# The closing sums: reloading the expert rows, adding them to the attention and residual accumulator, and storing the output

A Trainium2 kernel in raw Bass, reviewed for correctness before it was run.

## The reference

~~~python
import numpy as np
import jax
import jax.numpy as jnp
def _softmax(x, axis=-1):
    return jax.nn.softmax(x, axis=axis)
def _gelu(x):
    return jax.nn.gelu(x, approximate=True)
def _silu(x):
    return jax.nn.silu(x)
def _sigmoid(x):
    return jax.nn.sigmoid(x)
def _layernorm(x, axis=-1, eps=1e-05):
    m = jnp.mean(x, axis=axis, keepdims=True)
    v = jnp.var(x, axis=axis, keepdims=True)
    return (x - m) / jnp.sqrt(v + eps)
def _scatter_add(tgt, idx, src, axis=0):
    return tgt.at[idx].add(src)
def _segment_sum(src, seg, n):
    return jax.ops.segment_sum(src, seg, n)
kernel_name = 'mk_prb_d1_jaxref_r8_7ed714'
def setup_inputs(seed: int=0):
    np.random.seed(seed)
    _w = jnp.asarray
    def _L0_attn_setup():
        import jax, jax.numpy as jnp
        import numpy as np
        DIM = 128
        KV_DIM = 128
        WINDOW_SIZE = 64
        B, S = (2, 256)
        def _sliding_window_attention(m, q_w, q_b, k_w, k_b, v_w, v_b, window_size):
            Bsz, Seq, D = m.shape
            q = m @ q_w + q_b
            k = m @ k_w + k_b
            v = m @ v_w + v_b
            half = window_size // 2
            offsets = jnp.arange(-half, half + 1)
            idx = jnp.arange(Seq)[:, None] + offsets[None, :]
            valid = (idx >= 0) & (idx < Seq)
            idx_c = jnp.clip(idx, 0, Seq - 1)
            k_band = k[:, idx_c]
            v_band = v[:, idx_c]
            scale = 1.0 / jnp.sqrt(jnp.float32(D))
            scores = jnp.einsum('bsd,bswd->bsw', q, k_band) * scale
            scores = jnp.where(valid[None, :, :], scores, -jnp.inf)
            weights = jax.nn.softmax(scores, axis=-1)
            return jnp.einsum('bsw,bswd->bsd', weights, v_band)
        key = jax.random.key(seed)
        ks = jax.random.split(key, 12)
        w_scale = 1.0 / np.sqrt(DIM)
        return {'x': jax.random.normal(ks[0], (B, S, DIM), dtype=jnp.float32), 'nm_w1': jax.random.normal(ks[1], (DIM, KV_DIM), dtype=jnp.float32) * w_scale, 'nm_b1': jnp.zeros((KV_DIM,), dtype=jnp.float32), 'nm_w2': jax.random.normal(ks[2], (KV_DIM, DIM), dtype=jnp.float32) * w_scale, 'nm_b2': jnp.zeros((DIM,), dtype=jnp.float32), 'q_w': jax.random.normal(ks[3], (DIM, DIM), dtype=jnp.float32) * w_scale, 'q_b': jnp.zeros((DIM,), dtype=jnp.float32), 'k_w': jax.random.normal(ks[4], (DIM, DIM), dtype=jnp.float32) * w_scale, 'k_b': jnp.zeros((DIM,), dtype=jnp.float32), 'v_w': jax.random.normal(ks[5], (DIM, DIM), dtype=jnp.float32) * w_scale, 'v_b': jnp.zeros((DIM,), dtype=jnp.float32)}
    _L0_attn_in = _L0_attn_setup()
    def _L0_ffn_setup():
        import jax, jax.numpy as jnp
        import numpy as np
        B, S, H, F, E, K = (4, 512, 128, 512, 8, 2)
        LN_EPS = 1e-05
        key = jax.random.key(seed)
        kx, kr, k1, k2 = jax.random.split(key, 4)
        x = jax.random.normal(kx, (B, S, H), dtype=jnp.float32)
        gamma = jnp.ones((H,), jnp.float32)
        beta = jnp.zeros((H,), jnp.float32)
        Wr = jax.random.normal(kr, (H, E), jnp.float32) * 0.02
        br = jnp.zeros((E,), jnp.float32)
        W1 = jax.random.normal(k1, (E, H, F), jnp.float32) * (1.0 / np.sqrt(H))
        b1 = jnp.zeros((E, F), jnp.float32)
        W2 = jax.random.normal(k2, (E, F, H), jnp.float32) * (1.0 / np.sqrt(F))
        b2 = jnp.zeros((E, H), jnp.float32)
        return {'x': x, 'gamma': gamma, 'beta': beta, 'Wr': Wr, 'br': br, 'W1': W1, 'b1': b1, 'W2': W2, 'b2': b2}
    _L0_ffn_in = _L0_ffn_setup()
    _d = {'L0_attn_x': _L0_attn_in['x'], 'L0_attn_nm_w1': _L0_attn_in['nm_w1'], 'L0_attn_nm_b1': _L0_attn_in['nm_b1'], 'L0_attn_nm_w2': _L0_attn_in['nm_w2'], 'L0_attn_nm_b2': _L0_attn_in['nm_b2'], 'L0_attn_q_w': _L0_attn_in['q_w'], 'L0_attn_q_b': _L0_attn_in['q_b'], 'L0_attn_k_w': _L0_attn_in['k_w'], 'L0_attn_k_b': _L0_attn_in['k_b'], 'L0_attn_v_w': _L0_attn_in['v_w'], 'L0_attn_v_b': _L0_attn_in['v_b'], 'L0_ffn_gamma': _L0_ffn_in['gamma'], 'L0_ffn_beta': _L0_ffn_in['beta'], 'L0_ffn_Wr': _L0_ffn_in['Wr'], 'L0_ffn_br': _L0_ffn_in['br'], 'L0_ffn_W1': _L0_ffn_in['W1'], 'L0_ffn_b1': _L0_ffn_in['b1'], 'L0_ffn_W2': _L0_ffn_in['W2'], 'L0_ffn_b2': _L0_ffn_in['b2']}
    _x0 = _d['L0_attn_x']
    _d['L0_attn_x'] = jax.random.normal(jax.random.fold_in(jax.random.key(seed), 1), (4, 512, 128), dtype=_x0.dtype)
    del _x0
    return _d
def reference(L0_attn_x, L0_attn_nm_w1, L0_attn_nm_b1, L0_attn_nm_w2, L0_attn_nm_b2, L0_attn_q_w, L0_attn_q_b, L0_attn_k_w, L0_attn_k_b, L0_attn_v_w, L0_attn_v_b, L0_ffn_gamma, L0_ffn_beta, L0_ffn_Wr, L0_ffn_br, L0_ffn_W1, L0_ffn_b1, L0_ffn_W2, L0_ffn_b2):
    def _L0_attn_ref(x, nm_w1, nm_b1, nm_w2, nm_b2, q_w, q_b, k_w, k_b, v_w, v_b):
        import jax, jax.numpy as jnp
        import numpy as np
        DIM = 128
        KV_DIM = 128
        WINDOW_SIZE = 64
        B, S = (2, 256)
        def _sliding_window_attention(m, q_w, q_b, k_w, k_b, v_w, v_b, window_size):
            Bsz, Seq, D = m.shape
            q = m @ q_w + q_b
            k = m @ k_w + k_b
            v = m @ v_w + v_b
            half = window_size // 2
            offsets = jnp.arange(-half, half + 1)
            idx = jnp.arange(Seq)[:, None] + offsets[None, :]
            valid = (idx >= 0) & (idx < Seq)
            idx_c = jnp.clip(idx, 0, Seq - 1)
            k_band = k[:, idx_c]
            v_band = v[:, idx_c]
            scale = 1.0 / jnp.sqrt(jnp.float32(D))
            scores = jnp.einsum('bsd,bswd->bsw', q, k_band) * scale
            scores = jnp.where(valid[None, :, :], scores, -jnp.inf)
            weights = jax.nn.softmax(scores, axis=-1)
            return jnp.einsum('bsw,bswd->bsd', weights, v_band)
        h = jax.nn.relu(x @ nm_w1 + nm_b1)
        m = h @ nm_w2 + nm_b2
        return _sliding_window_attention(m, q_w, q_b, k_w, k_b, v_w, v_b, WINDOW_SIZE)
    def _L0_ffn_ref(x, gamma, beta, Wr, br, W1, b1, W2, b2):
        import jax, jax.numpy as jnp
        import numpy as np
        B, S, H, F, E, K = (4, 512, 128, 512, 8, 2)
        LN_EPS = 1e-05
        residual = x
        mu = jnp.mean(x, axis=-1, keepdims=True)
        var = jnp.var(x, axis=-1, keepdims=True)
        xn = (x - mu) * jax.lax.rsqrt(var + LN_EPS) * gamma + beta
        probs = jax.nn.softmax(xn @ Wr + br, axis=-1)
        scores, idx = jax.lax.top_k(probs, K)
        def expert_fn(w):
            W1_e, b1_e, W2_e, b2_e = w
            return jax.nn.relu(xn @ W1_e + b1_e) @ W2_e + b2_e
        full = jax.lax.map(expert_fn, (W1, b1, W2, b2))
        full = jnp.moveaxis(full, 0, 2)
        c = jnp.einsum('ef,efh->eh', jax.nn.relu(b1), W2) + b2
        c_total = c.sum(axis=0)
        sel_full = jnp.take_along_axis(full, idx[..., None], axis=2)
        c_sel = c[idx]
        output = jnp.sum(scores[..., None] * (sel_full - c_sel + c_total), axis=2)
        return residual + output
    x = L0_attn_x
    xn = _layernorm(x, axis=-1)
    x = x + _L0_attn_ref(xn, L0_attn_nm_w1, L0_attn_nm_b1, L0_attn_nm_w2, L0_attn_nm_b2, L0_attn_q_w, L0_attn_q_b, L0_attn_k_w, L0_attn_k_b, L0_attn_v_w, L0_attn_v_b) + _L0_ffn_ref(xn, L0_ffn_gamma, L0_ffn_beta, L0_ffn_Wr, L0_ffn_br, L0_ffn_W1, L0_ffn_b1, L0_ffn_W2, L0_ffn_b2)
    return x
_drawn_inputs = setup_inputs
def setup_inputs(seed=0):
    import zlib
    import numpy as np
    out = dict(_drawn_inputs(seed))
    spreads = {'L0_attn_nm_b1': (0.0, 0.406),
     'L0_attn_nm_b2': (0.0, 0.1),
     'L0_attn_q_b': (0.0, 0.8),
     'L0_attn_k_b': (0.0, 2.0),
     'L0_attn_v_b': (0.0, 0.1),
     'L0_ffn_gamma': (1.0, 0.2),
     'L0_ffn_beta': (0.0, 0.27),
     'L0_ffn_br': (0.0, 0.1),
     'L0_ffn_b1': (0.0, 0.273),
     'L0_ffn_b2': (0.0, 0.1)}
    factors = {'L0_attn_k_w': 2.724}
    for name, (base, spread) in spreads.items():
        noise = np.random.default_rng([zlib.crc32(name.encode()), seed]).standard_normal(out[name].shape)
        drawn = base * np.exp(spread * noise) if base else spread * noise
        out[name] = jnp.asarray(drawn.astype(out[name].dtype))
    for name, factor in factors.items():
        out[name] = (out[name] * factor).astype(out[name].dtype)
    return out
~~~

## The kernel before

This version passed the check below.

Parts that the change does not touch are left out, as marked.

~~~python
import concourse.bass as bass
from concourse import mybir
from contextlib import ExitStack
def build(nc, x, nm_w1, nm_b1, nm_w2, nm_b2, q_w, q_b, k_w, k_b, v_w, v_b,
          gamma, beta, Wr, br, W1, b1, W2, b2, out):
    f32 = mybir.dt.float32
    i32 = mybir.dt.int32
    u32 = mybir.dt.uint32
    bf16 = mybir.dt.bfloat16
    ALU = mybir.AluOpType
    ACT = mybir.ActivationFunctionType
    AX = mybir.AxisListType.X
    P = 128
    B, S, H = x.shape
    E, _, F = W1.shape
    K = 2
    N = B * S
    TB = S // P
    NT = N // P
    FC = F // P
    HALF = 32
    WIN = P + 2 * HALF
    CH = WIN - P
    PADK = (TB + 1) * P
    EPS = 1e-5
    SCALE = float(H) ** -0.5
    NEG = -1e30
    ROW = H + 2
    GATE, DEST = H, H + 1
    REG = N + P
    MAXBLK = (N * K - E) // P + E
    POOL_SUMS = (2, 3)
    NOWHERE = 1 << 20
    U = 3
    WARMUP = 40
    IT = MAXBLK // U
    WX = F + FC + H
    FA = 3
    assert H == P and TB == 4 and E % TB == 0 and MAXBLK == U * IT and N * K // P >= E
    xt = x.rearrange("b (t p) h -> p (b t) h", p=P)
    ot = out.rearrange("b (t p) h -> p (b t) h", p=P)
    disp = nc.dram_tensor("disp", [E * REG + P, ROW], f32, kind="Internal").ap()
    ysel = nc.dram_tensor("ysel", [K * N, H], f32, kind="Internal").ap()
    yt = ysel.rearrange("(k t p) h -> p k t h", k=K, p=P)
    ctx = ExitStack()
    with ctx:
        def sb(name, shape, dt=f32):
            return ctx.enter_context(nc.sbuf_tensor(name, shape, dt))
        def sem(name):
            return ctx.enter_context(nc.semaphore(name))
        ident = sb("ident", [P, P])
        upper = sb("upper", [P, P], bf16)
        ones = sb("ones", [P, P], bf16)
        ones_e = sb("ones_e", [P, P])
        minus_half = sb("minus_half", [P, TB])
        identb = sb("identb", [P, P], bf16)
        band = sb("band", [P, TB, WIN], bf16)
        iota_e = sb("iota_e", [P, E])
        region = sb("region", [P, E])
        iota_j = sb("iota_j", [1, MAXBLK])
        iota_128 = sb("iota_128", [1, NT])
        one_row = sb("one_row", [1, E])
        warm = sb("warm", [1, 1])
        padrow = sb("padrow", [P, ROW])
        w1_sb = sb("w1_sb", [H, H])
# ... lines 66 to 74 left out
        NROWS = E * FC + E + 6
# ... lines 76 to 131 left out
        pTb = sb("pTb", [CH, TB, P])
        acc = sb("acc", [P, NT, H])
        rb1 = sb("rb1", [P, E * FC])
        cw = sb("cw", [P, E, H])
# ... lines 136 to 144 left out
        ys = sb("ys", [P, MAXBLK, H])
        yk = sb("yk", [P, K, NT, H])
        bank = [ctx.enter_context(nc.psum_tensor(f"bank{i}", [P, 512], f32)) for i in range(8)]
        def tiles(i):
# ... lines 149 to 156 left out
        pTa_ps, pTb_ps = tiles(7), tiles(6)
        cw_ps = tiles(7)
        fold_ps = bank[0][:, 0:3 * H].rearrange("p (a c) -> p a c", a=3)
        kqb_ps = bank[1][:, 0:2]
        w2T_ps = bank[5][:, 0:H]
        vb_ps, b2_ps = bank[6][:, 0:H], bank[6][:, H:2 * H]
        sums_ps = bank[7][:, 2 * H:2 * H + 2 * E].rearrange("p (a e) -> p a e", a=2)
        cols_ps = bank[7][:, 0:NROWS]
        h_ps = [[tiles(i) for i in pair] for pair in ((0, 1), (2, 4), (5, 6))]
        xgT_ps = tiles(3)
        y_ps = tiles(7)
        x_in = [sem(f"x_in{b}") for b in range(B)]
        rows_in = sem("rows_in")
        b_in = sem("b_in")
        w1_in = sem("w1_in")
        w2_in = sem("w2_in")
        wr_in = sem("wr_in")
        br_in = sem("br_in")
        wa_in = sem("wa_in")
        vb_in = sem("vb_in")
        W1_in = sem("W1_in")
        W2_in = sem("W2_in")
        pads_out = sem("pads_out")
        sent = sem("sent")
        xg_in = [sem(f"xg_in{s}") for s in range(U)]
        y_out = sem("y_out")
        yk_in = [sem(f"yk_in{b}") for b in range(B)]
        stored = sem("stored")
        (consts, routing_consts, ident_ok, cols_t, cols_ok, stat1, var1, rstd1, xn_ok, stat2, var2, rstd2, nmr_ok, z_ok,
         wg_ok, xT_t, xnT_ok, shift_ok, logit_t, scaled_ok, lg_ok, best_ok, rel_ok, erel_ok, esum_ok, einv_ok, gate_ok,
         idx_ok, idxf_ok, oh_ok, mask_ok, msum_ok, before_ok, rank_t, slot_ok, ohslot_ok, pos_ok,
         sums_t, sums_ok, w2T_t, w2T_ok, fold_t, fold_ok, kqb_t, kqb_ok, vb_ok, h1_t, h1_ok, k_t, k_ok, q_t, q_ok, v_t, v_ok,
         total_t, table, counts_ok, table_ok, s_t, nmax_ok, prob_ok, pT_t, pTa_ok, pTb_ok, pinv_ok,
         pv_t, acc_ok, res_ok, c_t, c_ok, cstep, d_ok,
         xgT_t, xgT_ok, meta_ok, w1b_ok, w1c_ok, h_t0, h_t1, h_act_ok, h_dve_ok, y_t, yd_ok, y_ok, sum_ok, out_ok,
         const_step, free_zero, one_ok, psum_ok) = [sem(n) for n in (
             "consts routing_consts ident_ok cols_t cols_ok stat1 var1 rstd1 xn_ok stat2 var2 rstd2 nmr_ok z_ok "
             "wg_ok xT_t xnT_ok shift_ok logit_t scaled_ok lg_ok best_ok rel_ok erel_ok esum_ok einv_ok gate_ok "
             "idx_ok idxf_ok oh_ok mask_ok msum_ok before_ok rank_t slot_ok ohslot_ok pos_ok "
             "sums_t sums_ok w2T_t w2T_ok fold_t fold_ok kqb_t kqb_ok vb_ok h1_t h1_ok k_t k_ok q_t q_ok v_t v_ok "
             "total_t table counts_ok table_ok s_t nmax_ok prob_ok pT_t pTa_ok pTb_ok pinv_ok "
             "pv_t acc_ok res_ok c_t c_ok cstep d_ok "
             "xgT_t xgT_ok meta_ok w1b_ok w1c_ok h_t0 h_t1 h_act_ok h_dve_ok y_t yd_ok y_ok sum_ok out_ok "
             "const_step free_zero one_ok psum_ok").split()]
        block = ctx.enter_context(nc.Block())
        def table_values(table_row, j, engine, top, count=U):
            return nc.values_load_multi_w_load_instructions(
                table_row[0:1, bass.ds(j, count)], engines=[engine], min_val=0, max_val=top,
                skip_runtime_bounds_check_because="starts and experts are clamped to top; a count is at most N")[1]
        @block.sync
        def _(sp):
            def load_x(b):
                sp.dma_start(x_sb[:, TB * b:TB * b + TB, :], xt[:, TB * b:TB * b + TB, :]).then_inc(x_in[b], 16)
            load_x(0)
            sp.dma_start(w1_sb[:, :], nm_w1).then_inc(w1_in, 16)
            sp.dma_start(wr_sb[:, :], Wr).then_inc(wr_in, 16)
            load_x(1)
            sp.dma_start(w2_sb[:, :], nm_w2).then_inc(w2_in, 16)
            for i, w in enumerate((k_w, q_w, v_w)):
                sp.dma_start(wkqv[:, i, :], w).then_inc(wa_in, 16)
            sp.dma_start(br_bc[:, :], br.partition_broadcast(P)).then_inc(br_in, 16)
            load_x(2)
            sp.dma_start(vb_bc[:, :], v_b.partition_broadcast(P)).then_inc(vb_in, 16)
            sp.dma_start(W2s[:, :, :, :], W2.rearrange("e (c p) h -> p e c h", p=P)).then_inc(W2_in, 16)
            load_x(3)
            sp.dma_start(W1x[:, :, 0:F], W1.rearrange("e h f -> h e f")).then_inc(W1_in, 16)
            sp.wait_ge(routing_consts, 1)
            sp.dma_start(disp[E * REG:E * REG + P, :], padrow[:, :]).then_inc(pads_out, 16)
            sp.wait_ge(counts_ok, 1)
            counts = [n for e in (0, E // 2) for n in table_values(count_i, e, mybir.EngineType.SP, N, E // 2)]
            for e in range(E):
                sp.dma_start(disp[bass.ds(counts[e] + e * REG, P), :], padrow[:, :]).then_inc(pads_out, 16)
            sp.wait_ge(pads_out, 16 * (E + 1))
            sp.wait_ge(sent, 16 * NT * K)
            def load_block(r, s):
                sp.dma_start(xg[:, s, :], disp[bass.ds(r, P), :]).then_inc(xg_in[s], 16)
            sp.wait_ge(table_ok, 1)
            starts = table_values(start_i, 0, mybir.EngineType.SP, E * REG)
            for s in range(U):
                load_block(starts[s], s)
            with sp.Fori(1, IT) as it:
                starts = table_values(start_i, U * it, mybir.EngineType.SP, E * REG)
                for s in range(U):
                    sp.wait_ge(xgT_t, U * it - U + s + 1)
                    sp.wait_ge(meta_ok, U * it - U + s + 1)
                    load_block(starts[s], s)
            sp.wait_ge(y_out, 16 * MAXBLK)
            for b in range(0, B, 2):
                sp.dma_start(yk[:, 0, TB * b:TB * b + TB, :], yt[:, 0, TB * b:TB * b + TB, :]).then_inc(yk_in[b], 16)
                sp.dma_start(yk[:, 1, TB * b:TB * b + TB, :], yt[:, 1, TB * b:TB * b + TB, :]).then_inc(yk_in[b], 16)
            for b in range(B):
                sp.wait_ge(out_ok, b + 1)
                sp.dma_start(ot[:, TB * b:TB * b + TB, :], acc[:, TB * b:TB * b + TB, :]).then_inc(stored, 16)
            sp.wait_ge(stored, 16 * B)
        @block.gpsimd
        def _(pool):
            g = nc.gpsimd
            g.memset(ident[:, :], 0.0)
            g.memset(minus_half[:, :], -0.5).then_inc(const_step, 1)
            pool.wait_ge(const_step, 1)
            g.affine_select(out=ident[:, :], in_=ident[:, :], compare_op=ALU.not_equal, fill=1.0,
                            base=0, pattern=[[-1, P]], channel_multiplier=1).then_inc(ident_ok, 1)
            g.dma_start(rows[0:B2, :], b1.rearrange("e (c p) -> (e c) p", p=P)).then_inc(b_in, 16)
            g.dma_start(rows[B2:B2 + E, :], b2).then_inc(b_in, 16)
            g.memset(identb[:, :], 0.0)
            g.memset(upper[:, :], 0.0)
            g.memset(band[:, :, :], 0.0)
            g.memset(padrow[:, :], 0.0).then_inc(const_step, 1)
            def small_constants():
                g.iota(iota_e[:, :], pattern=[[1, E]], base=0, channel_multiplier=0,
                       allow_small_or_imprecise_dtypes=True)
                g.iota(region[:, :], pattern=[[REG, E]], base=0, channel_multiplier=0,
                       allow_small_or_imprecise_dtypes=True)
                g.iota(iota_j[:, :], pattern=[[1, MAXBLK]], base=0, channel_multiplier=0,
                       allow_small_or_imprecise_dtypes=True)
                g.iota(iota_128[:, :], pattern=[[P, NT]], base=0, channel_multiplier=0,
                       allow_small_or_imprecise_dtypes=True)
                g.iota(zrow[:, :, :, DEST:DEST + 1].rearrange("p t k o -> p t (k o)"),
                       pattern=[[P, NT], [N, K]], base=0, channel_multiplier=1,
                       allow_small_or_imprecise_dtypes=True)
                pool.wait_ge(const_step, 2)
                g.memset(padrow[:, DEST:DEST + 1], float(NOWHERE))
                g.affine_select(out=upper[:, :], in_=upper[:, :], compare_op=ALU.is_ge, fill=1.0,
                                base=0, pattern=[[-1, P]], channel_multiplier=1).then_inc(routing_consts, 1)
            def band_constants():
                g.affine_select(out=identb[:, :], in_=identb[:, :], compare_op=ALU.not_equal, fill=1.0,
                                base=0, pattern=[[-1, P]], channel_multiplier=1)
                g.affine_select(out=band[:, :, :], in_=band[:, :, :], compare_op=ALU.is_ge, fill=NEG,
                                base=0, pattern=[[0, TB], [1, WIN]], channel_multiplier=-1).then_inc(const_step, 1)
                pool.wait_ge(const_step, 3)
                g.affine_select(out=band[:, :, :], in_=band[:, :, :], compare_op=ALU.is_ge, fill=NEG,
                                base=2 * HALF, pattern=[[0, TB], [-1, WIN]], channel_multiplier=1).then_inc(const_step, 1)
                pool.wait_ge(const_step, 4)
                g.memset(band[:, 0, 0:HALF], NEG)
                g.memset(band[:, TB - 1, HALF + P:WIN], NEG).then_inc(consts, 1)
            def inverse_root(l, b, var, done):
                pool.wait_ge(var, b + 1)
                g.tensor_tensor(rstd[:, l, TB * b:TB * b + TB], veps[:, l, TB * b:TB * b + TB],
                                minus_half[:, :], ALU.pow).then_inc(done, 1)
                if l == 1:
                    pool.wait_ge(done, b + 1)
                    g.tensor_tensor(nmr[:, TB * b:TB * b + TB], negmean[:, TB * b:TB * b + TB],
                                    rstd[:, 1, TB * b:TB * b + TB], ALU.mult).then_inc(nmr_ok, 1)
# ... lines 300 to 308 left out
            for b in range(B):
                pool.wait_ge(pos_ok, b + 1)
                pool.wait_ge(gate_ok, b + 1)
                pool.wait_ge(z_ok, b + 1)
                if b == 0:
                    send(0, 0, range(TB // 2))
                    inverse_root(1, 1, var2, rstd2)
                    inverse_root(0, 2, var1, rstd1)
                    send(0, 0, range(TB // 2, TB))
                else:
                    send(b, 0)
                if b == 1:
                    inverse_root(1, 3, var2, rstd2)
                send(b, 1)
                if b == 0:
                    inverse_root(0, 3, var1, rstd1)
                    inverse_root(1, 2, var2, rstd2)
            def send_back(j):
                pool.wait_ge(y_ok, j + 1)
                pool.wait_ge(meta_ok, j + 1)
                g.indirect_dma_start(ysel[:, :], bass.IndirectOffsetOnAxis(ap=meta_d[:, j:j + 1], axis=0),
                                     ys[:, j, :], None, bounds_check=K * N - 1, oob_is_err=False).then_inc(y_out, 16)
            def residual(n):
                b, what, half = n // 6, n % 6 // 2, n % 2
                ts = slice(TB * b + TB // 2 * half, TB * b + TB // 2 * half + TB // 2)
                part = (x_sb[:, ts, :], xn[:, ts, :], vb_bc[:, :].unsqueeze(1).to_broadcast([P, TB // 2, H]))[what]
                if n == 0:
                    pool.wait_ge(acc_ok, B)
                elif n >= 2:
                    pool.wait_ge(res_ok, n - 1)
                g.tensor_tensor(acc[:, ts, :], acc[:, ts, :], part, ALU.add).then_inc(res_ok, 1)
            for j in range(MAXBLK):
                send_back(j)
                if j < 6 * B:
                    residual(j)
            for b in POOL_SUMS:
                ts = slice(TB * b, TB * b + TB)
                pool.wait_ge(yk_in[b], 32)
                pool.wait_ge(res_ok, 6 * B)
                g.tensor_tensor(acc[:, ts, :], acc[:, ts, :], yk[:, 0, ts, :], ALU.add).then_inc(psum_ok, 1)
        @block.vector
        def _(dve):
            v_ = nc.vector
            def norm1_stats(b):
                dve.wait_ge(x_in[b], 16)
                for t in range(TB * b, TB * b + TB):
                    last = v_.bn_stats(stats[:, 0, t, :], x_sb[:, t, :])
                last.then_inc(stat1, 1)
                dve.wait_ge(stat1, 2 * b + 1)
                for t in range(TB * b, TB * b + TB):
                    last = v_.bn_aggr(mv[:, 0, t, :], stats[:, 0, t, :])
                last.then_inc(stat1, 1)
                dve.wait_ge(stat1, 2 * b + 2)
                v_.tensor_scalar(veps[:, 0, TB * b:TB * b + TB], mv[:, 0, TB * b:TB * b + TB, 1], EPS, None,
                                 ALU.add).then_inc(var1, 1)
            def norm1_apply(b):
                dve.wait_ge(rstd1, b + 1)
                for t in range(TB * b, TB * b + TB):
                    last = v_.tensor_scalar(xn[:, t, :], x_sb[:, t, :], mv[:, 0, t, 0:1], rstd[:, 0, t:t + 1],
                                            ALU.subtract, ALU.mult)
                last.then_inc(xn_ok, 1)
            def norm2_stats(b):
                dve.wait_ge(xn_ok, b + 1)
                for t in range(TB * b, TB * b + TB):
                    last = v_.bn_stats(stats[:, 1, t, :], xn[:, t, :])
                last.then_inc(stat2, 1)
# ... lines 375 to 380 left out
                v_.tensor_scalar(veps[:, 1, TB * b:TB * b + TB], mv[:, 1, TB * b:TB * b + TB, 1], EPS, None,
                                 ALU.add).then_inc(var2, 1)
            def shift_logits(b):
                ts = slice(TB * b, TB * b + TB)
                dve.wait_ge(nmr_ok, b + 1)
                v_.tensor_tensor(shift[:, ts, :], nmr[:, ts].unsqueeze(2).to_broadcast([P, TB, E]),
                                 wg_sum[:, :].unsqueeze(1).to_broadcast([P, TB, E]), ALU.mult).then_inc(shift_ok, 1)
                dve.wait_ge(shift_ok, 2 * b + 1)
                v_.tensor_tensor(shift[:, ts, :], shift[:, ts, :], br_bc[:, :].unsqueeze(1).to_broadcast([P, TB, E]),
                                 ALU.add).then_inc(shift_ok, 1)
            def choose(b):
                ts = slice(TB * b, TB * b + TB)
                dve.wait_ge(logit_t, b + 1)
                v_.tensor_tensor(scaled[:, ts, :], logit_ps[:, ts, :],
                                 rstd[:, 1, ts].unsqueeze(2).to_broadcast([P, TB, E]), ALU.mult).then_inc(scaled_ok, 1)
                dve.wait_ge(scaled_ok, b + 1)
                dve.wait_ge(shift_ok, 2 * b + 2)
                v_.tensor_tensor(lg[:, ts, :], scaled[:, ts, :], shift[:, ts, :], ALU.add).then_inc(lg_ok, 1)
                dve.wait_ge(lg_ok, b + 1)
                for t in range(TB * b, TB * b + TB):
# ... lines 401 to 415 left out
                dve.wait_ge(oh_ok, b + 1)
                v_.tensor_tensor(mask[:, ts, :], oh[:, ts, 0, :], oh[:, ts, 1, :], ALU.add).then_inc(mask_ok, 1)
                dve.wait_ge(mask_ok, b + 1)
                with nc.allow_low_precision("counts up to 16 are exact in bfloat16"):
                    v_.tensor_reduce(msum[:, b, :], mask[:, ts, :].rearrange("p t e -> p e t"), AX,
                                     ALU.add).then_inc(msum_ok, 1)
                dve.wait_ge(msum_ok, b + 1)
                v_.tensor_tensor(before[:, b + 1, :], before[:, b, :], msum[:, b, :], ALU.add).then_inc(before_ok, 1)
            def weights(b):
                ts = slice(TB * b, TB * b + TB)
                dve.wait_ge(erel_ok, b + 1)
                v_.tensor_reduce(esum[:, ts], erel[:, ts, :], AX, ALU.add).then_inc(esum_ok, 1)
                dve.wait_ge(esum_ok, b + 1)
                v_.reciprocal(einv[:, ts], esum[:, ts]).then_inc(einv_ok, 1)
# ... lines 430 to 432 left out
            def place(b):
                ts = slice(TB * b, TB * b + TB)
                dve.wait_ge(rank_t, b + 1)
                v_.tensor_tensor(slot[:, ts, :], rank_ps[:, ts, :], region[:, :].unsqueeze(1).to_broadcast([P, TB, E]),
                                 ALU.add).then_inc(slot_ok, 1)
                dve.wait_ge(slot_ok, b + 1)
                v_.tensor_tensor(ohslot[:, ts, :, :], oh[:, ts, :, :],
                                 slot[:, ts, :].unsqueeze(2).to_broadcast([P, TB, K, E]), ALU.mult).then_inc(ohslot_ok, 1)
                dve.wait_ge(ohslot_ok, b + 1)
                with nc.allow_low_precision("whole numbers below 2 ** 24, summed in float32"):
                    v_.tensor_reduce(pos[:, ts, :].rearrange("p t k -> p (t k)"),
                                     ohslot[:, ts, :, :].rearrange("p t k e -> p (t k) e"), AX,
                                     ALU.add).then_inc(pos_ok, 1)
            def maxima(b):
                for h in range(2):
                    dve.wait_ge(s_t, 2 * b + h + 1)
                    v_.tensor_reduce(nmax[:, b % 2, 2 * h:2 * h + 2], s_ps[h][:, :, 0:WIN], AX, ALU.max,
                                     negate=True).then_inc(nmax_ok, 1)
            v_.memset(one_row[:, :], 1.0).then_inc(one_ok, 1)
            v_.memset(before[:, 0, :], 0.0)
            v_.memset(ones[:, :], 1.0)
# ... lines 454 to 456 left out
            v_.memset(kT[:, :, 0:HALF], 0.0)
            v_.memset(kT[:, :, HALF + S:PADK], 0.0).then_inc(free_zero, 1)
            norm1_stats(0)
            norm1_apply(0)
# ... lines 461 to 467 left out
            v_.tensor_copy(wg_sum[:, :], sums_ps[:, 0, :])
            v_.tensor_tensor(br_bc[:, :], br_bc[:, :], sums_ps[:, 1, :], ALU.add).then_inc(sums_ok, 1)
            dve.wait_ge(sums_ok, 1)
            dve.wait_ge(routing_consts, 1)
# ... lines 472 to 474 left out
            dve.wait_ge(kqb_t, 1)
            v_.tensor_tensor(vb_bc[:, :], vb_bc[:, :], vb_ps, ALU.add)
            v_.tensor_copy(b2_sum[:, :], b2_ps).then_inc(vb_ok, 1)
            def table_of_blocks():
# ... lines 479 to 485 left out
                after(v_.tensor_tensor(over[:, :, :], total_ps[0:1, :].unsqueeze(2).to_broadcast([1, E, NT]),
                                       iota_128[:, :].unsqueeze(1).to_broadcast([1, E, NT]), ALU.is_gt))
                after(v_.tensor_reduce(nblk[:, :], over[:, :, :], AX, ALU.add))
                after(v_.tensor_tensor_scan(incl[:, :], one_row[:, :], nblk[:, :], 0.0, ALU.mult, ALU.add))
                after(v_.tensor_tensor(past[:, :, :], iota_j[:, :].unsqueeze(2).to_broadcast([1, MAXBLK, E]),
                                       incl[:, :].unsqueeze(1).to_broadcast([1, MAXBLK, E]), ALU.is_ge))
                after(v_.tensor_tensor(pastn[:, :, :], past[:, :, :],
                                       nblk[:, :].unsqueeze(1).to_broadcast([1, MAXBLK, E]), ALU.mult))
                v_.tensor_reduce(eb[:, :], past[:, :, :], AX, ALU.add)
                after(v_.tensor_reduce(excl[:, :], pastn[:, :, :], AX, ALU.add))
                v_.tensor_scalar(expert_i[:, :], eb[:, :], float(E - 1), None, ALU.min)
                after(v_.tensor_tensor(jrel[:, :], iota_j[:, :], excl[:, :], ALU.subtract))
                after(v_.tensor_scalar(startf[:, :], eb[:, :], float(REG), None, ALU.mult))
                after(v_.scalar_tensor_tensor(startf[:, :], jrel[:, :], float(P), startf[:, :], ALU.mult, ALU.add))
                v_.tensor_scalar(start_i[:, :], startf[:, :], float(E * REG), None, ALU.min).then_inc(table_ok, 1)
            def constant_rows():
                dve.wait_ge(c_ok, E // TB)
                v_.tensor_reduce(c_tot[:, :], cw[:, :, :].rearrange("p e h -> p h e"), AX, ALU.add).then_inc(cstep, 1)
                dve.wait_ge(cstep, 1)
                v_.tensor_tensor(c_tot[:, :], c_tot[:, :], b2_sum[:, :], ALU.add).then_inc(cstep, 1)
                dve.wait_ge(cstep, 2)
                v_.tensor_tensor(W1x[:, :, F + FC:WX], c_tot[:, :].unsqueeze(1).to_broadcast([P, E, H]), cw[:, :, :],
# ... lines 508 to 512 left out
            def attended(b):
                dve.wait_ge(pinv_ok, b + 1)
                dve.wait_ge(pv_t, b + 1)
                v_.tensor_tensor(acc[:, TB * b:TB * b + TB, :], pv_ps,
                                 pinv[:, b % 2, :].unsqueeze(2).to_broadcast([P, TB, H]), ALU.mult).then_inc(acc_ok, 1)
            norm1_apply(1)
# ... lines 519 to 527 left out
            for b in range(B):
# ... lines 529 to 537 left out
                if b == 0:
                    norm2_stats(2)
                    norm1_apply(3)
                    norm2_stats(3)
                else:
                    maxima(b)
                    attended(b - 1)
# ... lines 545 to 552 left out
            def relu_part(j, s):
                dve.wait_ge(h_t1, j + 1)
                dve.wait_ge(w1c_ok, j + 1)
                for c in range(FA, FC):
                    last = v_.tensor_scalar(hT[:, s, c, :], h_ps[s][1][:, c - FA, :], w1c[:, s, F + c:F + c + 1], 0.0,
                                            ALU.add, ALU.max)
                last.then_inc(h_dve_ok, 1)
            def take_meta(j, s, value):
# ... lines 561 to 563 left out
            def add_constant(j, s):
                dve.wait_ge(y_t, j + 1)
                if not isinstance(j, int) or j >= U:
                    dve.wait_ge(y_ok, j - U + 1)
                v_.tensor_tensor(yd[:, s, :], y_ps[:, s, :], w1c[:, s, F + FC:WX], ALU.add).then_inc(yd_ok, 1)
            probs_turned(B - 1)
            dve.wait_ge(W1_in, 16)
            dve.wait_ge(w1b_ok, 1)
            dve.wait_ge(d_ok, 1)
            experts = table_values(expert_i, 0, mybir.EngineType.DVE, E - 1)
            take_w1(0, 0, experts[0])
            take_w1(1, 1, experts[1])
            attended(B - 1)
            take_meta(0, 0, 16)
            take_meta(1, 1, 16)
            relu_part(0, 0)
            def expert_step(j, s, it, ahead2, ahead1, e):
                if ahead2:
                    take_w1(j + 2, (s + 2) % U, e)
                    loads = (s + 2) // U + 1
                    take_meta(j + 2, (s + 2) % U, 16 * loads if it is None else 16 * it + 16 * loads)
                if ahead1:
                    relu_part(j + 1, (s + 1) % U)
                add_constant(j, s)
            experts = table_values(expert_i, 2, mybir.EngineType.DVE, E - 1)
            for s in range(U):
                expert_step(s, s, None, True, True, experts[s])
            with dve.Fori(1, IT - 1) as it:
                experts = table_values(expert_i, U * it + 2, mybir.EngineType.DVE, E - 1)
                for s in range(U):
                    expert_step(U * it + s, s, it, True, True, experts[s])
            experts = table_values(expert_i, MAXBLK - U, mybir.EngineType.DVE, E - 1)
            for s in range(U):
                expert_step(U * (IT - 1) + s, s, IT - 1, s + 2 < U, s + 1 < U, experts[U - 1])
            for b in range(B):
                ts = slice(TB * b, TB * b + TB)
                dve.wait_ge(yk_in[b], 32)
                if b in POOL_SUMS:
                    dve.wait_ge(psum_ok, POOL_SUMS.index(b) + 1)
                else:
                    v_.tensor_tensor(acc[:, ts, :], acc[:, ts, :], yk[:, 0, ts, :], ALU.add).then_inc(sum_ok, 1)
                    dve.wait_ge(sum_ok, b + 1)
                v_.tensor_tensor(acc[:, ts, :], acc[:, ts, :], yk[:, 1, ts, :], ALU.add).then_inc(out_ok, 1)
        @block.scalar
        def _(act):
            a_ = nc.scalar
            act.wait_ge(one_ok, 1)
            a_.activation(warm[:, :], one_row[:, 0:1], ACT.Exp)
            for i, src in enumerate((nm_b1, nm_b2, q_b, k_b, gamma, beta)):
                act.dma_start(rows[NB1 + i:NB1 + i + 1, :], src.unsqueeze(0)).then_inc(rows_in, 16)
            def xn_turned(b):
                act.wait_ge(xT_t, b + 1)
                a_.activation(xnT[:, b % 3, :], xT_ps[b].rearrange("p t c -> p (t c)"), ACT.Copy).then_inc(xnT_ok, 1)
            def normed(b, tiles_done=range(TB)):
                act.wait_ge(nmr_ok, b + 1)
                act.wait_ge(xn_ok, b + 1)
                for t in tiles_done:
                    last = a_.activation(zrow[:, TB * b + t, :, 0:H],
                                         xn[:, TB * b + t, :].unsqueeze(1).to_broadcast([P, K, H]), ACT.Identity,
                                         bias=nmr[:, TB * b + t:TB * b + t + 1],
                                         scale=rstd[:, 1, TB * b + t:TB * b + t + 1])
                if TB - 1 in tiles_done:
                    last.then_inc(z_ok, 1)
            def hidden(b):
                act.wait_ge(h1_t, b + 1)
                a_.activation(h1T[:, b % 2, HALF:HALF + S], h1_ps[:, :], ACT.Relu,
                              bias=cols[:, NB1:NB1 + 1]).then_inc(h1_ok, 1)
            def exps_routing(b):
# ... lines 632 to 639 left out
            a_.activation(rb1[:, :], cols[:, 0:E * FC], ACT.Relu).then_inc(cols_ok, 1)
            act.wait_ge(free_zero, 1)
            hidden(0)
            normed(0, range(TB // 2))
# ... lines 644 to 707 left out
            def turn_block(j, s):
                act.wait_ge(xgT_t, max(j + 1, 2) if isinstance(j, int) else j + 1)
                a_.activation(xgT[:, s, :], xgT_ps[:, s, :], ACT.Identity,
                              bias=cols[:, BE:BE + 1], scale=cols[:, GA:GA + 1]).then_inc(xgT_ok, 1)
            def relu_part(j, s):
                act.wait_ge(h_t0, j + 1)
                for c in range(FA):
                    last = a_.activation(hT[:, s, c, :], h_ps[s][0][:, c, :], ACT.Relu, bias=w1c[:, s, F + c:F + c + 1])
                last.then_inc(h_act_ok, 1)
            def weigh(j, s):
                act.wait_ge(yd_ok, j + 1)
                act.wait_ge(meta_ok, j + 1)
                a_.activation(ys[:, bass.ds(j, 1), :].rearrange("p o h -> p (o h)"), yd[:, s, :], ACT.Copy, scale=meta_g[:, bass.ds(j, 1)]).then_inc(y_ok, 1)
            turn_block(0, 0)
            turn_block(1, 1)
            relu_part(0, 0)
            def expert_step(j, s, ahead2, ahead1, behind1):
                if ahead2:
                    turn_block(j + 2, (s + 2) % U)
                if ahead1:
                    relu_part(j + 1, (s + 1) % U)
                if behind1:
                    weigh(j - 1, (s - 1) % U)
            for s in range(U):
                expert_step(s, s, True, True, s >= 1)
            with act.Fori(1, IT - 1) as it:
                for s in range(U):
                    expert_step(U * it + s, s, True, True, True)
            for s in range(U):
                expert_step(U * (IT - 1) + s, s, s + 2 < U, s + 1 < U, True)
            weigh(MAXBLK - 1, U - 1)
            act.wait_ge(y_out, 16 * MAXBLK)
            for b in range(1, B, 2):
                act.dma_start(yk[:, 0, TB * b:TB * b + TB, :], yt[:, 0, TB * b:TB * b + TB, :]).then_inc(yk_in[b], 16)
                act.dma_start(yk[:, 1, TB * b:TB * b + TB, :], yt[:, 1, TB * b:TB * b + TB, :]).then_inc(yk_in[b], 16)
        @block.tensor
        def _(pe):
            t_ = nc.tensor
            def turn_xn(b):
                pe.wait_ge(xn_ok, b + 1)
                for i in range(TB):
                    last = t_.transpose(xT_ps[b][:, i, :], xn[:, TB * b + i, :], ident[:, :])
                last.then_inc(xT_t, 1)
            def hidden(b):
                pe.wait_ge(xnT_ok, b + 1)
                if b >= 1:
                    pe.wait_ge(k_ok, b)
                t_.matmul(h1_ps[:, :], w1_sb[:, :], xnT[:, b % 3, :], start=True, stop=True).then_inc(h1_t, 1)
            def logits(b):
                pe.wait_ge(xnT_ok, b + 1)
                if b >= 1:
                    pe.wait_ge(slot_ok, b)
                for i in range(TB):
                    last = t_.matmul(logit_ps[:, TB * b + i, :], xnT[:, b % 3, i * P:(i + 1) * P], wg[:, :],
                                     start=True, stop=True)
                last.then_inc(logit_t, 1)
            pe.wait_ge(free_zero, 1)
            for _ in range(WARMUP):
                t_.matmul(bank[4][:, 0:P], ones[:, :], ones[:, :], start=True, stop=True)
            pe.wait_ge(ident_ok, 1)
            turn_xn(0)
# ... lines 769 to 774 left out
            pe.wait_ge(wr_in, 16)
            for i, c in enumerate((GA, BE)):
                last = t_.matmul(sums_ps[:, i, :], cols[:, c:c + 1].to_broadcast([H, P]), wr_sb[:, :], start=True, stop=True)
            last.then_inc(sums_t, 1)
# ... lines 779 to 807 left out
            def turn_probs(b):
                pe.wait_ge(prob_ok, 2 * b + 2)
                if b >= 1:
                    pe.wait_ge(pTa_ok, b)
                    pe.wait_ge(pTb_ok, b)
                else:
                    pe.wait_ge(c_ok, E // TB)
                for i in range(TB):
# ... lines 816 to 837 left out
            for b in range(B):
# ... lines 839 to 848 left out
                for i in range(TB + 1):
                    if b == 0 and i == TB:
                        pe.wait_ge(vb_ok, 1)
                    last = t_.matmul(pv_ps[:, i, :] if i < TB else v4_ps, h1T[:, b % 2, i * P:(i + 1) * P],
                                     fold[:, 2, :], start=True, stop=True)
                last.then_inc(v_t, 1)
# ... lines 855 to 859 left out
                if b == 0:
# ... lines 861 to 870 left out
                    turn_xn(2)
                else:
                    pe.wait_ge(v_ok, b + 1)
                    turn_probs(b - 1)
# ... lines 875 to 902 left out
            def first(j, s, turned):
                if not turned:
                    pe.wait_ge(xgT_ok, j + 1)
                pe.wait_ge(w1c_ok, j + 1)
                for half, done in enumerate((h_t0, h_t1)):
                    for f in range(FA * half, FC if half else FA):
                        last = t_.matmul(h_ps[s][half][:, f - FA * half, :], w1c[:, s, f * P:(f + 1) * P], xgT[:, s, :],
                                         start=True, stop=True)
# ... lines 911 to 943 left out
_INS = ['L0_attn_x', 'L0_attn_nm_w1', 'L0_attn_nm_b1', 'L0_attn_nm_w2', 'L0_attn_nm_b2', 'L0_attn_q_w',
        'L0_attn_q_b', 'L0_attn_k_w', 'L0_attn_k_b', 'L0_attn_v_w', 'L0_attn_v_b', 'L0_ffn_gamma', 'L0_ffn_beta',
        'L0_ffn_Wr', 'L0_ffn_br', 'L0_ffn_W1', 'L0_ffn_b1', 'L0_ffn_W2', 'L0_ffn_b2']
_OUTS = [((4, 512, 128), 'float32')]
def kernel(**inputs):
# ... lines 949 to 954 left out
    for name in _INS:
        a = _np.ascontiguousarray(inputs[name])
        arrays[f"in_{name}_dram"] = a
        args.append(nc.dram_tensor(f"in_{name}_dram", a.shape, _mybir.dt.from_np(a.dtype), kind="ExternalInput").ap())
    for i, (shape, dtype) in enumerate(_OUTS):
        dt = _mybir.dt.from_np(_np.dtype(dtype))
        args.append(nc.dram_tensor(f"out_{i}_dram", shape, dt, kind="ExternalOutput").ap())
# ... lines 962 to 965 left out
~~~

## The change

The tail of the kernel should get shorter. The first-choice and second-choice expert rows get separate semaphores, and all first-choice loads are issued ahead of the second-choice loads, so VectorE can start adding as soon as the first rows land. GpSimd no longer takes part in these sums: VectorE does both additions for every batch after one wait on the residual additions. The last batch is stored in two halves so that the final store is smaller and its first half leaves earlier.

~~~diff
--- before.py
+++ after.py
@@ -28,15 +28,15 @@
     ROW = H + 2
     GATE, DEST = H, H + 1
     REG = N + P
     MAXBLK = (N * K - E) // P + E
-    POOL_SUMS = (2, 3)
     NOWHERE = 1 << 20
     U = 3
     WARMUP = 40
     IT = MAXBLK // U
     WX = F + FC + H
     FA = 3
+    OUT_PARTS = [slice(TB * b, TB * b + TB) for b in range(B - 1)] + [slice(NT - TB, NT - TB // 2), slice(NT - TB // 2, NT)]
     assert H == P and TB == 4 and E % TB == 0 and MAXBLK == U * IT and N * K // P >= E
     xt = x.rearrange("b (t p) h -> p (b t) h", p=P)
     ot = out.rearrange("b (t p) h -> p (b t) h", p=P)
     disp = nc.dram_tensor("disp", [E * REG + P, ROW], f32, kind="Internal").ap()
@@ -179,26 +179,26 @@
         pads_out = sem("pads_out")
         sent = sem("sent")
         xg_in = [sem(f"xg_in{s}") for s in range(U)]
         y_out = sem("y_out")
-        yk_in = [sem(f"yk_in{b}") for b in range(B)]
+        yk_in = [[sem(f"yk_in{k}_{b}") for b in range(B)] for k in range(K)]
         stored = sem("stored")
         (consts, routing_consts, ident_ok, cols_t, cols_ok, stat1, var1, rstd1, xn_ok, stat2, var2, rstd2, nmr_ok, z_ok,
          wg_ok, xT_t, xnT_ok, shift_ok, logit_t, scaled_ok, lg_ok, best_ok, rel_ok, erel_ok, esum_ok, einv_ok, gate_ok,
          idx_ok, idxf_ok, oh_ok, mask_ok, msum_ok, before_ok, rank_t, slot_ok, ohslot_ok, pos_ok,
          sums_t, sums_ok, w2T_t, w2T_ok, fold_t, fold_ok, kqb_t, kqb_ok, vb_ok, h1_t, h1_ok, k_t, k_ok, q_t, q_ok, v_t, v_ok,
          total_t, table, counts_ok, table_ok, s_t, nmax_ok, prob_ok, pT_t, pTa_ok, pTb_ok, pinv_ok,
          pv_t, acc_ok, res_ok, c_t, c_ok, cstep, d_ok,
          xgT_t, xgT_ok, meta_ok, w1b_ok, w1c_ok, h_t0, h_t1, h_act_ok, h_dve_ok, y_t, yd_ok, y_ok, sum_ok, out_ok,
-         const_step, free_zero, one_ok, psum_ok) = [sem(n) for n in (
+         const_step, free_zero, one_ok, ) = [sem(n) for n in (
              "consts routing_consts ident_ok cols_t cols_ok stat1 var1 rstd1 xn_ok stat2 var2 rstd2 nmr_ok z_ok "
              "wg_ok xT_t xnT_ok shift_ok logit_t scaled_ok lg_ok best_ok rel_ok erel_ok esum_ok einv_ok gate_ok "
              "idx_ok idxf_ok oh_ok mask_ok msum_ok before_ok rank_t slot_ok ohslot_ok pos_ok "
              "sums_t sums_ok w2T_t w2T_ok fold_t fold_ok kqb_t kqb_ok vb_ok h1_t h1_ok k_t k_ok q_t q_ok v_t v_ok "
              "total_t table counts_ok table_ok s_t nmax_ok prob_ok pT_t pTa_ok pTb_ok pinv_ok "
              "pv_t acc_ok res_ok c_t c_ok cstep d_ok "
              "xgT_t xgT_ok meta_ok w1b_ok w1c_ok h_t0 h_t1 h_act_ok h_dve_ok y_t yd_ok y_ok sum_ok out_ok "
-             "const_step free_zero one_ok psum_ok").split()]
+             "const_step free_zero one_ok ").split()]
         block = ctx.enter_context(nc.Block())
         def table_values(table_row, j, engine, top, count=U):
             return nc.values_load_multi_w_load_instructions(
                 table_row[0:1, bass.ds(j, count)], engines=[engine], min_val=0, max_val=top,
@@ -240,15 +240,16 @@
                     sp.wait_ge(xgT_t, U * it - U + s + 1)
                     sp.wait_ge(meta_ok, U * it - U + s + 1)
                     load_block(starts[s], s)
             sp.wait_ge(y_out, 16 * MAXBLK)
-            for b in range(0, B, 2):
-                sp.dma_start(yk[:, 0, TB * b:TB * b + TB, :], yt[:, 0, TB * b:TB * b + TB, :]).then_inc(yk_in[b], 16)
-                sp.dma_start(yk[:, 1, TB * b:TB * b + TB, :], yt[:, 1, TB * b:TB * b + TB, :]).then_inc(yk_in[b], 16)
-            for b in range(B):
-                sp.wait_ge(out_ok, b + 1)
-                sp.dma_start(ot[:, TB * b:TB * b + TB, :], acc[:, TB * b:TB * b + TB, :]).then_inc(stored, 16)
-            sp.wait_ge(stored, 16 * B)
+            for k in range(K):
+                for b in range(0, B, 2):
+                    ts = slice(TB * b, TB * b + TB)
+                    sp.dma_start(yk[:, k, ts, :], yt[:, k, ts, :]).then_inc(yk_in[k][b], 16)
+            for i, ts in enumerate(OUT_PARTS):
+                sp.wait_ge(out_ok, i + 1)
+                sp.dma_start(ot[:, ts, :], acc[:, ts, :]).then_inc(stored, 16)
+            sp.wait_ge(stored, 16 * len(OUT_PARTS))
         @block.gpsimd
         def _(pool):
             g = nc.gpsimd
             g.memset(ident[:, :], 0.0)
@@ -340,13 +341,8 @@
             for j in range(MAXBLK):
                 send_back(j)
                 if j < 6 * B:
                     residual(j)
-            for b in POOL_SUMS:
-                ts = slice(TB * b, TB * b + TB)
-                pool.wait_ge(yk_in[b], 32)
-                pool.wait_ge(res_ok, 6 * B)
-                g.tensor_tensor(acc[:, ts, :], acc[:, ts, :], yk[:, 0, ts, :], ALU.add).then_inc(psum_ok, 1)
         @block.vector
         def _(dve):
             v_ = nc.vector
             def norm1_stats(b):
@@ -594,16 +590,17 @@
                     expert_step(U * it + s, s, it, True, True, experts[s])
             experts = table_values(expert_i, MAXBLK - U, mybir.EngineType.DVE, E - 1)
             for s in range(U):
                 expert_step(U * (IT - 1) + s, s, IT - 1, s + 2 < U, s + 1 < U, experts[U - 1])
+            dve.wait_ge(res_ok, 6 * B)
             for b in range(B):
                 ts = slice(TB * b, TB * b + TB)
-                dve.wait_ge(yk_in[b], 32)
-                if b in POOL_SUMS:
-                    dve.wait_ge(psum_ok, POOL_SUMS.index(b) + 1)
-                else:
-                    v_.tensor_tensor(acc[:, ts, :], acc[:, ts, :], yk[:, 0, ts, :], ALU.add).then_inc(sum_ok, 1)
-                    dve.wait_ge(sum_ok, b + 1)
+                dve.wait_ge(yk_in[0][b], 16)
+                v_.tensor_tensor(acc[:, ts, :], acc[:, ts, :], yk[:, 0, ts, :], ALU.add).then_inc(sum_ok, 1)
+            for ts in OUT_PARTS:
+                b = ts.start // TB
+                dve.wait_ge(yk_in[1][b], 16)
+                dve.wait_ge(sum_ok, b + 1)
                 v_.tensor_tensor(acc[:, ts, :], acc[:, ts, :], yk[:, 1, ts, :], ALU.add).then_inc(out_ok, 1)
         @block.scalar
         def _(act):
             a_ = nc.scalar
@@ -736,11 +733,12 @@
             for s in range(U):
                 expert_step(U * (IT - 1) + s, s, s + 2 < U, s + 1 < U, True)
             weigh(MAXBLK - 1, U - 1)
             act.wait_ge(y_out, 16 * MAXBLK)
-            for b in range(1, B, 2):
-                act.dma_start(yk[:, 0, TB * b:TB * b + TB, :], yt[:, 0, TB * b:TB * b + TB, :]).then_inc(yk_in[b], 16)
-                act.dma_start(yk[:, 1, TB * b:TB * b + TB, :], yt[:, 1, TB * b:TB * b + TB, :]).then_inc(yk_in[b], 16)
+            for k in range(K):
+                for b in range(1, B, 2):
+                    ts = slice(TB * b, TB * b + TB)
+                    act.dma_start(yk[:, k, ts, :], yt[:, k, ts, :]).then_inc(yk_in[k][b], 16)
         @block.tensor
         def _(pe):
             t_ = nc.tensor
             def turn_xn(b):
~~~

## The check

The check is the build for the chip, then a run in the instruction-level simulator with its race detector on. The run must end, and the outputs must be finite and agree with the reference within bounds. The ways it can end:

A. it passes
B. a data race: two accesses to the same memory (SBUF, PSUM or DRAM) that nothing orders, a PSUM bank conflict among them
C. a semaphore race: a wait that different increments can meet, or an increment or clear that is not ordered with a wait and can change what the wait sees
D. deadlock or hang: instructions wait on each other for ever, whether the build finds the cycle, the simulator stops, or the run times out
E. NaN or inf turns up in an output or on the way
F. wrong values: finite, but they differ from the reference by more than the check allows
G. a read of memory that was never written or still holds another tile's data, or an access out of bounds
H. the build refuses the kernel: no space, an operand or instruction that the hardware rules do not allow, or a check of the builder such as low-precision accumulation
I. the chip stops the program with an error

## The review, before the run

The shapes give B=4, TB=4, NT=16, K=2, U=3 and E=8. MAXBLK is 4088 // 128 + 8 = 39, which is 3 × 13.

**`acc`, residual additions against the final sums (least trusted).** GpSimd writes `acc` in `residual(n)` for n = 0..23, since `j < 6 * B` and 39 > 24. Each call increments `res_ok`, so it ends at exactly 24. VectorE used to reach GpSimd's later additions through `psum_ok`, which is gone. The new `dve.wait_ge(res_ok, 6 * B)` stands before the first sum and needs all 24 increments, so every GpSimd write of every batch precedes it. The earlier VectorE writes in `attended` are ordered before GpSimd by `acc_ok, B`.

**Deadlock through that wait.** `residual(23)` comes after `send_back(23)`, which needs `y_ok` 24. That comes from ScalarE's `weigh`, which needs VectorE's `add_constant`. VectorE has issued all 39 expert steps before it waits. `acc_ok` 4 is reached by `attended(B - 1)`, also earlier. There is no cycle.

**`yk` loads.** SP issues b = 0, 2 and ScalarE issues b = 1, 3, each for k = 0 and 1. That makes eight DMAs, eight disjoint slices and eight semaphores. Each semaphore gets one increment of 16 and is waited on at 16, so no wait can be met by a mixture of two transfers. Both issuers still wait `y_out, 16 * MAXBLK` = 624, so all scatters into `ysel` have landed. `yk` is loaded once and not reused in the lines shown.

**First addition.** Each batch waits `yk_in[0][b]` and adds into its own four tiles of `acc`. `sum_ok` reaches 4, incremented only by VectorE in program order.

**Second addition.** `OUT_PARTS` is 0:4, 4:8, 8:12, 12:14 and 14:16, which covers all 16 tiles once. `ts.start // TB` gives 0, 1, 2, 3, 3. `dve.wait_ge(sum_ok, b + 1)` therefore asks for 1, 2, 3, 4, 4. This orders the same-engine read after write on `acc`, which program order alone would not secure. The two last parts are disjoint and both wait on `yk_in[1][3]`, which stays at 16.

**Stores.** `out_ok` rises to 5, and SP waits for `i + 1` = 1..5 in the same order as VectorE's parts. Each store reads only its own part, and no later instruction writes that part. `stored` receives 5 × 16 = 80, and the wait is `16 * len(OUT_PARTS)` = 80.

**End of GpSimd's program.** Its last instruction is now the scatter for block 38. SP and ScalarE wait for its completion through `y_out`, so nothing is left in flight.

**Build.** The semaphore list and its name string both lose only `psum_ok`; 89 names remain on each side. With the others the kernel holds 118, three more than before, against 256 per core in the Trainium skill's main page. The new names `yk_in{k}_{b}` are distinct. `OUT_PARTS` uses only constants defined above it. No visible use of `POOL_SUMS` or `psum_ok` remains. SBUF and PSUM allocations are unchanged.

**Indexing and layout.** `yt[:, k, ts, :]` and `ot[:, ts, :]` are the old slices written with variables, and the two-tile store only shortens one free dimension. Both inputs of the additions start at partition 0, so VectorE's hazard with inputs in different quadrants does not arise.

**Numerics.** Each element is still residual sum plus first choice plus second choice, in fp32 and in that order. Every element of `yk` that is read was loaded.

The remaining doubt is whether the left-out lines use a removed name, or whether the detector objects to several unwaited increments of `sum_ok`. The latter pattern already exists in the passing version: VectorE increments `var1` once per batch for GpSimd to wait on by count.

Chances: A 95%, B 1.5%, C 1%, D 0.5%, E 0.2%, F 0.5%, G 0.3%, H 0.8%, I 0.2%.

Forecast: A.

## The result

The version passed the check.

## Which parts matter

Each of these was run through the same check:

- the change without its part at lines 200 to 250 (from `"const_step free_zero one_ok psum_ok").split()]`) of the kernel before: was refused by the build ("ValueError: too many values to unpack (expected 89) /   line 959, in kernel: build(nc, *args) /   line 185, in build: (consts, routing_consts, ident_ok, cols_t, cols_ok, stat1, var1, rstd1, xn_ok, stat2, var2, rstd2, nmr_ok, z_ok,")

## Why

The run passed, so every ordering below was sufficient for the check. Of the parts, only one was run without, and it settles little beyond the name count.

**`acc` between GpSimd and VectorE.** GpSimd adds the residual in `residual(n)` for n = 0..23, each with `.then_inc(res_ok, 1)`. VectorE now performs all final sums, and `dve.wait_ge(res_ok, 6 * B)` requires all 24 increments first.

The line matters most for batch 3. `residual(23)` waits `res_ok, n - 1` = 22, so GpSimd itself confirms only the first 22 additions before its later scatters. Those scatters reach VectorE through `y_out` and then `yk_in`. The additions n = 22 and 23, the bias halves of batch 3 (22 // 6 = 3, 22 % 6 // 2 = 2), are confirmed by no wait on that path.

Before the change, batches 2 and 3 were covered by `pool.wait_ge(res_ok, 6 * B)` followed by `psum_ok`. Moving the sums to VectorE without carrying that wait over would have left those two additions of batch 3 to program order on GpSimd alone. That variant was not run.

**No cycle.** In VectorE's code the new wait stands after the last `expert_step`. In GpSimd's code `residual(23)` stands after `send_back(23)`, which needs `y_ok` to reach 24. ScalarE raises `y_ok` in `weigh` once VectorE's `add_constant` has raised `yd_ok`. All 39 of those additions precede the wait in VectorE's order, so what GpSimd needs from VectorE is already issued.

**Loads.** The eight DMAs fill disjoint slices of `yk`, each with its own semaphore, waited on at 16. With the old semaphore per batch, a wait of 16 in place of 32 could have been met by a mixture of the two transfers. The Trainium skill's DMA page describes that for transfers sharing a semaphore. The new shape `yk_in[k][b]` makes 16 the right number. The mixed form was not run.

**Two sums on one engine.** The second addition reads what the first wrote. `dve.wait_ge(sum_ok, b + 1)` with `b = ts.start // TB` asks for 1, 2, 3, 4, 4, and `sum_ok` ends at 4. Waiting by part index instead would have asked for 5 on the last part and never been met (not run).

**Stores.** `OUT_PARTS` covers tiles 0:4, 4:8, 8:12, 12:14 and 14:16, which is 16 tiles once each. `out_ok` rises to 5 and SP waits for 1 to 5 in the same order. `stored` receives 80, and the wait is `16 * len(OUT_PARTS)`. Keeping the old loop of four waits and four-tile stores would have let the fourth store read tiles 14 and 15 before their last addition was ordered (not run).

**Names.** The run with the part at lines 200 to 250 left out was refused with "too many values to unpack (expected 89)". The tuple had lost `psum_ok` while the string kept it, so 90 names met 89 targets. This confirms that the two lists must shrink together and that the changed version has 89.

That part also holds SP's loads and stores, but the build stopped at the unpacking, so the run says nothing about them. Whether the detector would have reported a missing `res_ok` or `sum_ok` wait is not settled either.

## On a chip

The pass says nothing about time: whether VectorE alone finishes the sums sooner than VectorE and GpSimd together, and whether the split last store gains anything, is left for a chip; nothing shown measures it. The Trainium skill's VectorE page reports stale same-engine reads on trn2 between consecutive instructions with no semaphore, and says that one intervening VectorE instruction removed them. Here at least three stand between the two sums of a batch, so those measurements do not show that the chip would go wrong without the `sum_ok` wait; the page does say that AWS's compiler treats such a read as needing a semaphore.

## The review in hindsight

The review was right. Its deciding step was to put `dve.wait_ge(res_ok, 6 * B)` against the removed `psum_ok`, count 24 increments, and then check that the wait could not close a cycle. Its counts for `sum_ok` (1, 2, 3, 4, 4), `out_ok` (5) and `stored` (80) cover other places where a split last batch could have gone wrong.

Its statement that "89 names remain on each side" is borne out by the refused run, whose message expects 89 targets, and by the pass, in which the unpacking succeeded. The two doubts it kept, a removed name in the left-out lines and several unwaited increments of `sum_ok`, were closed by the pass.

It could have gone one step further and said which additions the new wait alone confirms, namely n = 22 and 23 on batch 3. The `res_ok, n - 1` line shows it. This does not change the conclusion.

## What to carry to other kernels

When work moves from one engine to another, list every wait the old engine performed before it and find each one again on the new engine. When a stage is split into unequal parts, recount each semaphore by part and by batch separately, since the two indices no longer agree. When a semaphore is removed from a positional list of names, shorten both the targets and the names: the run with only one of them shortened was refused by the build.
